# A change to a kernel

A Trainium2 kernel in raw Bass. Each change is traced through the code before it is run; then its result is given, and at the end why.

## The inputs

From the reference program:

~~~python
kernel_name = 'mk_vit_tower_d2_tok_img1024_r4_d8ce14'
~~~

The reference program's inputs, by name, type and shape:

~~~text
x: float32 [16, 3, 96, 96]
L0_tok_W_lin: float32 [256, 768]
L0_tok_b_lin: float32 [256]
L0_tok_class_token: float32 [1, 1, 256]
L0_tok_position_embeddings: float32 [1, 37, 256]
L0_attn_w_q: float32 [256, 1024]
L0_attn_w_k: float32 [256, 1024]
L0_attn_w_v: float32 [256, 1024]
L0_attn_w_o: float32 [1024, 256]
L0_attn_rel_bias_table: float32 [32, 16]
L0_ffn_router_w: float32 [7, 256]
L0_ffn_w_gate: float32 [7, 256, 1024]
L0_ffn_w_up: float32 [7, 256, 1024]
L0_ffn_w_down: float32 [7, 1024, 256]
L0_ffn_sw_gate: float32 [1, 256, 1024]
L0_ffn_sw_up: float32 [1, 256, 1024]
L0_ffn_sw_down: float32 [1, 1024, 256]
L1_attn_W_delta: float32 [256, 256]
L1_attn_b_delta: float32 [256]
L1_attn_W_value: float32 [256, 256]
L1_attn_b_value: float32 [256]
L1_ffn_W_r: float32 [256, 256]
L1_ffn_W_k: float32 [256, 256]
L1_ffn_W_v: float32 [256, 256]
L1_ffn_mu_r: float32 [256]
L1_ffn_mu_k: float32 [256]
~~~

## The kernel

This version passes the check below. Parts that the changes do not touch are left out, as marked.

~~~python
import math
from contextlib import ExitStack
import numpy as np
import concourse.bass as bass
from concourse import mybir
F32 = mybir.dt.float32
F32R = mybir.dt.float32r
ACT = mybir.ActivationFunctionType
ALU = mybir.AluOpType
AX = mybir.AxisListType
P = 128
B = 16
# ... lines 13 to 28 left out
HID = 1024
KH = HID // P
# ... lines 31 to 49 left out
SP = SLOTS // ST
W1 = KD * HID
# ... lines 52 to 66 left out
BACK = KH * C - FRONT
# ... lines 68 to 73 left out
def vit_tower(nc, blocks, par, const, table, w_q, w_k, w_v, w_o, w_gate, w_up, w_down, w_l1, out):
    ctx = ExitStack()
    with ctx:
# ... lines 77 to 80 left out
        ws = sb("w_stage", 3 * W1)
# ... lines 82 to 101 left out
        wh = sb("w_hi", 3 * W1, F32R)
        wl = sb("w_lo", 3 * W1, F32R)
# ... lines 104 to 144 left out
        gh_h, gh_l = cr[:, 0:KH * SLOTS], cr[:, KH * SLOTS:2 * KH * SLOTS]
        G, R = KD * SLOTS, ST * D
        r0 = 2 * KH * SLOTS
        def xg(e):
            o = 2 * KH * SLOTS + (e % 2) * 2 * R
            return cr[:, o:o + G], cr[:, o + R:o + R + G]
        yw = 2 * KH * SLOTS + (E % 2) * 2 * R
# ... lines 152 to 175 left out
        L1AT = (HID // 2, HID + HID // 2, W1 + HID // 2, W1 + HID + HID // 2)
        def last_w(i, k, m):
            o = (L1AT[i] if i < 4 else 2 * W1 + KH // 2 * D) + k * D + m * P
            return ws[:, o:o + P]
# ... lines 180 to 194 left out
        s = {n: sem(n) for n in (
# ... lines 196 to 198 left out
            "v_mm v_ev_act v_ev_dve q_mm k_mm q_ev k_ev sc_mm sc_ev maxed shifted expd summed recip normed "
# ... lines 200 to 210 left out
        d_w = [sem(f"d_w{i}") for i in range(3)]
        w_hi = [sem(f"w_hi{i}") for i in range(3)]
        w_lo = [sem(f"w_lo{i}") for i in range(3)]
        HALVES = ("g0", "u0", "g1", "u1")
        PARTS = HALVES + ("dn",)
        d_e = {n: sem(f"d_{n}") for n in PARTS}
# ... lines 217 to 230 left out
        def piece(a, n, rows=KH):
            if n == "dn":
                return a[:, 2 * W1:2 * W1 + rows * D]
            return pat(a[:], (n[0] == "u") * W1 + int(n[1]) * (HID // 2), [HID, KD], [1, HID // 2])
        def tokens(t):
            return min(P, N - t * P)
        def columns(a, p, h):
            return pat(a[:], p * W1 + h * (INNER // 2), [INNER, KD], [1, INNER // 2])
        def unit(u):
            return (u // KH, u % KH) if u < KH else (1, u - KH + KH * C - FRONT if u < FRONT else u - FRONT)
# ... lines 241 to 271 left out
        def _(sp):
# ... lines 273 to 287 left out
            def part(p):
                return ws[:, p * W1:(p + 1) * W1]
            def rows(w, k):
                return w.rearrange("(k p) n -> p k n", p=P)
            sp.dma_start(part(2).rearrange("p (k n) -> p k n", k=KD), rows(w_v, KD)).then_inc(d_w[2], 16)
            sp.dma_start(part(1).rearrange("p (k n) -> p k n", k=KD), rows(w_k, KD)).then_inc(d_w[1], 16)
            sp.dma_start(part(0).rearrange("p (k n) -> p k n", k=KD), rows(w_q, KD)).then_inc(d_w[0], 16)
            sp.dma_start(cb[:, CB_ID:CB], const[:, CB_ID:CB]).then_inc(s["d_const"], 16)
            sp.wait_ge(s["bias_ev"], 1)
            sp.dma_start(brows.rearrange("h (q r) -> h q r", r=REL),
                         pat(bias_t, 0, [0, MR], [1, REL])).then_inc(s["d_brows"], 16)
            sp.wait_ge(s["d_brows"], 16)
            sp.wait_ge(s["gap_set"], 1)
            for b2 in range(2):
                sp.dma_start(bias[b2 * RT:b2 * RT + MR, :].rearrange("q (h k) -> q h k", k=T),
                             bass.AP(brows.tensor, brows.offset + T - 1, [[REL - 1, MR], [MR * REL, HEADS], [1, T]])
                             ).then_inc(s["d_bias"], 16)
            sp.wait_ge(w_lo[2], 1)
            sp.wait_ge(s["up_lo"], 1)
            sp.wait_ge(s["v_mm"], 1)
            sp.dma_start(part(2).rearrange("p (k n) -> p k n", k=HP), rows(w_o, HP)).then_inc(d_w[2], 16)
            def evicted(g):
                sp.wait_ge(s["v_ev_act"], g + 1)
                sp.wait_ge(s["v_ev_dve"], g + 1)
            def move(c, pair, to, rows):
                sp.dma_start(v_all[to:to + rows.shape[0], pair * INNER:(pair + 1) * INNER], rows).then_inc(d_vm[c], 16)
            def evicted_rows(g, r0, n):
                return v_rows_of(V_PAIR[g], r0, n) if V_PAIR[g] is not None else sq[r0:r0 + n, 0:INNER]
            def move_torn(g, i):
                r = torn(i)
                move(1, 6, r.start, evicted_rows(g, 3 * T, r.stop - r.start))
            evicted(0)
            move(0, 1, 0, evicted_rows(0, T, MR))
            evicted(1)
            move(0, 2, VR - MR, evicted_rows(1, T2 - MR, MR))
            sp.wait_ge(s["ln_lo"], 2)
            gather_tokens(3, (3 * T, 2 * T), (8 * T, T), (TORN * T + torn(2).start, T - torn(2).start))
            gather_tokens(4, (13 * T, 3 * T), (TORN * T + torn(1).start, GIVEN))
            sp.wait_ge(s["gap_set"], 4)
            evicted(2)
            move(1, 4, VR - MR, evicted_rows(2, T2 - MR, MR))
            move_torn(2, 0)
            evicted(3)
            move(0, 1, T2, evicted_rows(3, 0, MR))
            move(0, 2, 0, evicted_rows(3, T, MR))
            move(1, 4, 0, evicted_rows(3, T2, MR))
            move_torn(3, 2)
            evicted(4)
            move_torn(4, 1)
            move(1, 6, VR - MR, evicted_rows(4, T2 - MR, MR))
            def load(n, e, rows=KH):
                x = e % NX
                if n == "dn":
                    sp.dma_start(piece(ws, n, rows).rearrange("p (k n) -> p k n", k=rows),
                                 w_down[x].rearrange("(k p) n -> p k n", p=P)[:, 0:rows, :]).then_inc(d_e[n], 16)
                else:
                    w, j = (w_gate if n[0] == "g" else w_up), int(n[1])
                    sp.dma_start(piece(ws, n),
                                 w[x].rearrange("(k p) n -> p k n", p=P)[:, :, j * (HID // 2):(j + 1) * (HID // 2)]
                                 ).then_inc(d_e[n], 16)
            def fill_rows(i):
                sp.dma_start(xrows[i * FILL:(i + 1) * FILL, :].rearrange("(p r) n -> p (r n)", p=SP)
                             .rearrange("p (a b) -> p a b", b=2 * D),
                             pat(blank[0:SP, :], 0, [0, FILL // SP // 2], [1, 2 * D])).then_inc(s["d_zero"], 16)
            def reload(n, e, rows=KH):
                sp.wait_ge(lo_e[n], e)
                load(n, e, rows)
            sp.wait_ge(s["const_set"], 4)
            fill_rows(0)
            sp.wait_ge(w_lo[0], 1)
            sp.wait_ge(s["up_lo"], 3)
            sp.wait_ge(s["sc_ev"], 5)
            load("g0", 0)
            sp.wait_ge(s["sc_ev"], 6)
            fill_rows(1)
            sp.wait_ge(w_lo[1], 1)
            sp.wait_ge(s["sc_ev"], 7)
            load("u0", 0)
            sp.wait_ge(s["sc_ev"], 8)
            fill_rows(2)
            sp.wait_ge(s["sc_ev"], 9)
            load("g1", 0)
            sp.wait_ge(s["sc_ev"], 10)
            fill_rows(3)
# ... lines 372 to 379 stand in the diff
                reload(n, 1)
            reload("dn", 1)
            sp.wait_ge(s["d_rows"], 16 * 2 * TT)
            sp.dma_start(pat(x_rows[0:SP, :], 0, [D, ST], [1, D]), slot_rows(xrows, 0)).then_inc(s["d_x1"], 16)
            sp.dma_start(pat(x_rows[0:SP, :], R, [(E - 1) * D, ST], [1, (E - 1) * D]),
                         slot_rows(xrows, 1, E - 1)).then_inc(s["d_x2"], 16)
            for n in HALVES:
                reload(n, 2)
            for e in range(2, E):
                reload("dn", e)
                for n in HALVES:
                    reload(n, e + 1)
            reload("dn", E)
            reload("g0", NX)
            reload("u0", NX)
            sp.wait_ge(lo_e["g1"], NX)
            sp.wait_ge(lo_e["u1"], NX)
            sp.dma_start(pat(ws[:], L1AT[0], [HID, 4], [1, KD * D]),
                         w_l1[:, 0:4 * KD * D].rearrange("p (i n) -> p i n", i=4)).then_inc(s["d_l1"], 16)
            reload("dn", NX, KH // 2)
            sp.dma_start(ws[:, 2 * W1 + KH // 2 * D:2 * W1 + KH // 2 * D + KD * D],
                         w_l1[:, 4 * KD * D:L1W]).then_inc(s["d_l1"], 16)
            def send(m0, m1, c):
                sp.dma_start(out.rearrange("(m p) n -> p m n", p=P)[:, m0:m1, c * NC:(c + 1) * NC],
                             chunk(tmp[5], c)[:, m0:m1, :]).then_inc(s["d_out"], 16)
            sp.wait_ge(s["out0_ok"], KD)
            send(0, KD, 0)
            sp.wait_ge(s["out0_ok"], KD + 1)
            send(0, 1, 1)
            sp.wait_ge(s["out_ok"], 1)
            send(1, KD, 1)
            sp.wait_ge(s["d_out"], 16 * 3)
        @block.gpsimd
        def _(pool):
            g = nc.gpsimd
            g.memset(zero[:], 0.0).then_inc(s["const_set"], 1)
            g.memset(ones[:], 1.0 / D).then_inc(s["const_set"], 1)
            g.memset(eps[:], EPS).then_inc(s["const_set"], 1)
            for a in (xnf, xh, xl):
                g.memset(pat(a[:], N, [NT, KD], [1, NT - N]).bitcast(F32), 0.0).then_inc(s["pad_set"], 1)
            g.memset(bias[0:QR, :], 0.0).then_inc(s["gap_set"], 1)
            g.memset(sreg[0:QR, 0:3 * SC], 0.0).then_inc(s["gap_set"], 1)
            g.memset(blank[0:SP, :], 0.0).then_inc(s["const_set"], 1)
            for pair in (PPC + 1, PPC + 2):
                g.memset(v_all[0:VR, pair * INNER:(pair + 1) * INNER], 0.0).then_inc(s["gap_set"], 1)
            def half_low(n, e):
                pool.wait_ge(hi_e[n], e + 1)
                for k in range(KD):
                    o = W1 + k * HID + int(n[1]) * (HID // 2)
                    r = slice(o, o + HID // 2)
                    w = g.tensor_tensor(wl[:, r], ws[:, r], wh[:, r].bitcast(F32), ALU.subtract)
                w.then_inc(lo_e[n], 1)
            def down_low(e, rows=KH):
                pool.wait_ge(hi_e["dn"], e + 1)
                for k in range(0, rows, 2):
                    r = slice(2 * W1 + k * D, 2 * W1 + (k + 2) * D)
                    w = g.tensor_tensor(wl[:, r], ws[:, r], wh[:, r].bitcast(F32), ALU.subtract)
                w.then_inc(lo_e["dn"], 1)
            for p in (2, 1, 0):
                h = 0 if p == 2 else 1
                pool.wait_ge(w_hi[p], 2)
                if p == 1:
                    pool.wait_ge(s["ln_lo"], 2)
                for k in range(KD):
                    o = p * W1 + k * INNER + h * (INNER // 2)
                    r = slice(o, o + INNER // 2)
                    w = g.tensor_tensor(wl[:, r], ws[:, r], wh[:, r].bitcast(F32), ALU.subtract)
                w.then_inc(s["up_lo"], 1)
            for t in range(2 * HP + 1):
                if t < 2 * HP:
                    pool.wait_ge(s["maxed"], t + 1)
                    sc = tiles8(t)
                    g.tensor_tensor(sc, sc, pat(stat[0:QR, :], (t % 3) * 24, [1, 8], [0, T]),
                                    ALU.subtract).then_inc(s["shifted"], 1)
                if t >= 1:
                    u = t - 1
                    pool.wait_ge(s["recip"], u + 1)
                    sc = tiles8(u)
                    g.tensor_tensor(sc, sc, pat(stat[0:QR, :], (u % 3) * 24 + 16, [1, 8], [0, T]),
# ... lines 459 to 465 stand in the diff
            half_low("u0", 0)
            pool.wait_ge(hi_e["u1"], 1)
            for k in range(KD):
                if k == 1:
                    pool.wait_ge(s["gate_mul"], 1)
                r = slice(W1 + k * HID + HID // 2, W1 + (k + 1) * HID)
                w = g.tensor_tensor(wl[:, r], ws[:, r], wh[:, r].bitcast(F32), ALU.subtract)
            w.then_inc(lo_e["u1"], 1)
            pool.wait_ge(s["d_zero"], 80)
            for t in range(TT):
                pool.wait_ge(s["rows_set"], 1 if t < TA else 2)
                pool.wait_ge(s["xt_ok"], (1, 1, 2, 2, 3)[t])
                n = tokens(t)
                for k in range(2):
                    g.indirect_dma_start(xrows, bass.IndirectOffsetOnAxis(ap=row_i[0:n, k * TT + t:k * TT + t + 1], axis=0),
                                         xt_f[0:n, t * D:(t + 1) * D], None).then_inc(s["d_rows"], 16)
            half_low("u0", 1)
            half_low("u1", 1)
            down_low(1)
            pool.wait_ge(s["count_set"], 1)
            with pool.If(pool.value_load(count_i[0:1, 0:1]) <= HELD):
                for e in range(1, E):
                    half_low("u0", e + 1)
                    half_low("u1", e + 1)
                    down_low(e + 1)
                def fetch(t):
                    n = tokens(t)
                    for k, o in ((0, back0), (1, back1)):
                        g.indirect_dma_start(o[0:n, t * D:(t + 1) * D], None, yrows[:, :],
                                             bass.IndirectOffsetOnAxis(ap=row_i[0:n, k * TT + t:k * TT + t + 1], axis=0)
                                             ).then_inc(d_back[t], 16)
                pool.wait_ge(d_y[0], 16 * (E // 2))
                pool.wait_ge(d_y[1], 16 * (E // 2))
                for t in range(TT - 1):
                    fetch(t)
                pool.wait_ge(s["yw_hi"], ST)
                fetch(TT - 1)
            with pool.Else():
                def dense_expert(e):
                    def weigh(u):
                        pool.wait_ge(s["gate_mul"], e * 16 + (u + 1 - BACK))
                        pool.wait_ge(s["hid_lo"], e * 16 + (u - 1 - BACK))
                        g.tensor_tensor(wprod_b[:, (u % 2) * NC:(u % 2 + 1) * NC],
                                        prod_b[:, (u % 2) * NC:(u % 2 + 1) * NC],
                                        cbe[:, (u // 8) * NC:(u // 8 + 1) * NC], ALU.mult).then_inc(s["weighted"], 1)
                    def low(u):
                        pool.wait_ge(s["hid_hi"], e * 16 + (u + 1 - BACK))
                        g.tensor_tensor(hid_l[:, (u % 4) * NC:(u % 4 + 1) * NC],
                                        wprod_b[:, (u % 2) * NC:(u % 2 + 1) * NC],
                                        hid_h[:, (u % 4) * NC:(u % 4 + 1) * NC].bitcast(F32),
                                        ALU.subtract).then_inc(s["hid_lo"], 1)
                    weigh(0)
                    for u in range(1, 16):
                        weigh(u)
                        low(u - 1)
                    low(15)
                for i in range(2):
                    g.memset(wprod_b[:, i * NC:(i + 1) * NC], 0.0).then_inc(s["weighted"], 1)
                pool.wait_ge(s["cb_ev"], 2 * E)
                pool.wait_ge(s["weighted"], 2)
                def weighted_expert(e):
                    g.tensor_copy(cbe, cbc[:, bass.ds((e - 1) * N, N)]).then_inc(s["cbe_set"], 1)
                    pool.wait_ge(s["cbe_set"], e)
                    dense_expert(e)
                weighted_expert(1)
                with pool.Fori(2, NX) as e:
                    half_low("u0", e)
                    half_low("u1", e)
                    weighted_expert(e)
                g.memset(small[:, 16:17], 0.0).then_inc(s["xg_mm"], E - 1)
                half_low("u0", NX)
                down_low(NX, KH // 2)
            for c in range(C):
                for m in range(KD):
                    pool.wait_ge(s["ln_xn"], 8 + 2 * c + m)
                    g.tensor_scalar(pat(tmp[4], m * N + c * NC, [T, BC], [1, T]),
                                    pat(xnf[:], m * XW + c * BC * (T + 1), [T + 1, BC], [1, T]),
                                    small[:, 4 + m:5 + m], None, ALU.mult).then_inc(s["mixr_mul"], 1)
            for i, (m, c) in enumerate(MC[:3]):
                r = slice(m * N + c * NC, m * N + (c + 1) * NC)
                pool.wait_ge(s["gated"], i + 1)
                g.tensor_tensor(tmp[5][:, r], hT[:, r], tmp[2][:, r], ALU.add).then_inc(s["out0_ok"], 1)
        @block.scalar
        def _(act):
            a = nc.scalar
# ... lines 551 to 558 stand in the diff
            for k in range(FULL, KF):
                act.wait_ge(d_patch[k], 16)
                a.activation(wh[:, k * D:(k + 1) * D], wlin_s(k), ACT.Copy).then_inc(s["tok_hi"], 1)
                a.activation(patch_h[:, patch_at(k, 0)], patch_s(k, 0), ACT.Copy).then_inc(s["tok_hi"], 1)
            for k in range(FULL, KF):
                act.wait_ge(d_late[k // (KF // C)], 16)
                a.activation(patch_h[:, patch_at(k, 1)], patch_s(k, 1), ACT.Copy).then_inc(s["tok_hi"], 1)
            def preload(func, j):
                a.activation(small[:, 8 + j:9 + j], eps[:, 0:1], func)
            def square(L, c):
                if (L, c) in FINE:
                    for m in range(KD):
                        act.wait_ge(s["ln_xc"], centred(L, c) + m + 1)
                        a.activation(rows_of(sq, c, m), rows_of(xc, c, m), ACT.Square).then_inc(s["ln_sq"], 1)
                else:
                    act.wait_ge(s["ln_xc"], centred(L, c) + 1)
                    a.activation(chunk(sq[:], c), chunk(xc[:], c), ACT.Square).then_inc(s["ln_sq"], 1)
            def root(L, c):
                r = rstd[:, c * NC:(c + 1) * NC]
                act.wait_ge(s["ln_var"], 2 * L + c + 1)
                a.activation(r, var_bank(L, c), ACT.Ln, bias=eps[:, 0:1]).then_inc(s["ln_log"], 1)
                act.wait_ge(s["ln_log"], 2 * L + c + 1)
                a.activation(r, r, ACT.Exp, scale=-0.5).then_inc(s["ln_rs"], 1)
            def high(L, c):
                act.wait_ge(s["ln_xn"], 2 * L + c + 1)
                a.activation(chunk(xh[:], c, NT), chunk(xnf[:], c, NT), ACT.Copy).then_inc(s["ln_hi"], 1)
            def v_evac(g):
                act.wait_ge(s["v_mm"], 2 * g + 1)
                a.activation(v_half(g, 0), ps[0:V_ROWS[g], v_bank(g, 0), :], ACT.Copy).then_inc(s["v_ev_act"], 1)
            act.wait_ge(s["const_set"], 3)
            act.wait_ge(s["pad_set"], 3)
            square(0, 0)
            columns_high(2, 1)
            root(0, 0)
            columns_high(2, 0)
            high(0, 0)
            columns_high(1, 0)
            act.wait_ge(s["tok_mm"], 4)
            columns_high(0, 0)
            v_evac(0)
            columns_high(1, 1)
            square(0, 1)
            columns_high(0, 1)
            v_evac(1)
            root(0, 1)
            high(0, 1)
            def q_evac(n):
                hp, c = n // 2, n % 2
                act.wait_ge(s["q_mm"], n + 1)
                if hp >= 2:
                    act.wait_ge(s["sc_mm"], 2 * hp - 2)
                a.activation(qb[:, (hp % 2) * NT + c * NC:(hp % 2) * NT + (c + 1) * NC], bank(qk_bank(n), NC),
                             ACT.Copy).then_inc(s["q_ev"], 1)
            def k_evac(n):
                hp, c = n // 2, n % 2
                act.wait_ge(s["k_mm"], n + 1)
                if hp >= 2:
                    act.wait_ge(s["sc_mm"], 2 * hp - 2)
                a.activation(kb[:, (hp % 2) * N + c * NC:(hp % 2) * N + (c + 1) * NC], bank(qk_bank(n) + 1, NC),
                             ACT.Copy).then_inc(s["k_ev"], 1)
            for n in range(2):
                q_evac(n)
                k_evac(n)
            for t in range(2 * HP + 2):
                if t >= 2:
                    v = t - 2
                    act.wait_ge(s["pt_mm"], v + 1)
                    if v >= 2:
                        act.wait_ge(s["ctx_mm"], v - 1)
                    a.activation(pat(ptb[0:VR, :], (v % 2) * NC, [T, 8], [1, T]),
                                 pat(ps[0:VR, 2, :], 0, [RT, 8], [1, T]), ACT.Copy).then_inc(s["pt_ev"], 1)
                if t == 1:
                    v_evac(4)
# ... lines 632 to 640 stand in the diff
                if t == 0:
                    v_evac(2)
                    v_evac(3)
                if t >= 2:
# ... lines 645 to 656 stand in the diff
            square(1, 0)
            root(1, 0)
            high(1, 0)
            preload(ACT.Silu, 7)
            act.wait_ge(s["wo_mm"], 4)
            shared_down_high(0, s["dn0_hi"])
            def silu(e, u):
                done = 0 if isinstance(e, int) and e == 0 else e * 16 - BACK
                act.wait_ge(s["gu_mm"], done + (u + 1))
                if not (isinstance(e, int) and e == 0 and u < 2):
                    act.wait_ge(s["gate_mul"], done + (u - 1))
                a.activation(silu_b[:, (u % 2) * NC:(u % 2 + 1) * NC], bank(2 * (u % 2), NC),
                             ACT.Silu).then_inc(s["silu_ok"], 1)
            def shared_high(u):
                act.wait_ge(s["gate_mul"], u + 1)
                if u >= 4:
                    act.wait_ge(s["dn_mm"], u - 3)
                a.activation(hid_h[:, (u % 4) * NC:(u % 4 + 1) * NC], prod_b[:, (u % 2) * NC:(u % 2 + 1) * NC],
                             ACT.Copy).then_inc(s["hid_hi"], 1)
            def tokens_copy(i):
                n0, n1, b, o = XT[i]
                act.wait_ge(s["xt_mm"], i + 1)
                a.activation(xt_f[:, n0 * P:n1 * P], bank(b, (n1 - n0) * P, o), ACT.Copy).then_inc(s["xt_ok"], 1)
            for u in range(FRONT):
                silu(0, u)
                if u == 0:
                    shared_high(0)
                    square(1, 1)
                    tokens_copy(0)
                if u == 1:
                    log_exp_tables()
                    root(1, 1)
                    shared_high(1)
                    preload(ACT.Silu, 7)
                if u == 2:
                    high(1, 1)
                    shared_down_high(1, hi_e["dn"])
                if u in (4, 6):
                    tokens_copy(u // 2 - 1)
                if u >= 2:
                    shared_high(u)
                if u in (7, 8):
                    piece_high(("g0", "u0")[u - 7], 1)
            def weight_exponentials():
                act.wait_ge(s["rt_shift"], 1)
                a.activation(ex, ex, ACT.Exp).then_inc(s["rt_exp"], 1)
            def rows_high(e):
                act.wait_ge(s["xg_mm"], e)
                a.activation(xg(e)[0], turned(e), ACT.Copy).then_inc(s["g_xh"], 1)
            rows_high(1)
            act.wait_ge(s["gu_mm"], FRONT)
            piece_high("g1", 1)
            piece_high("u1", 1)
            act.wait_ge(s["dn_mm"], FRONT)
            piece_high("dn", 1)
            def back_silu(i):
                act.wait_ge(s["b_mm"], i + 1)
                a.activation(silu_k[:, (i % 2) * NC:(i % 2 + 1) * NC], bank(2 * (i % 2), NC),
                             ACT.Silu).then_inc(s["b_silu"], 1)
            def back_high(i):
                act.wait_ge(s["b_mul"], i + 1)
                a.activation(bh_h[:, i * NC:(i + 1) * NC], prod_k[:, (i % 2) * NC:(i % 2 + 1) * NC],
                             ACT.Copy).then_inc(s["b_hi"], 1)
            def scale_second(t):
                n = tokens(t)
                act.wait_ge(d_back[t], 32)
                a.activation(back1[0:n, t * D:(t + 1) * D], back1[0:n, t * D:(t + 1) * D], ACT.Copy,
                             scale=tok_w[0:n, TT + t:TT + t + 1]).then_inc(s["r_scaled"], 1)
            def back():
                back_silu(0)
                back_silu(1)
                for i in range(BACK):
                    back_high(i)
                    if i + 2 < BACK:
                        back_silu(i + 2)
            def dense_expert(e):
                def high(u):
                    act.wait_ge(s["weighted"], e * 16 + (u - 13))
                    act.wait_ge(s["dn_mm"], e * 16 + (u - 3 - BACK))
                    a.activation(hid_h[:, (u % 4) * NC:(u % 4 + 1) * NC], wprod_b[:, (u % 2) * NC:(u % 2 + 1) * NC],
                                 ACT.Copy).then_inc(s["hid_hi"], 1)
# ... lines 738 to 743 left out
            with act.If(act.value_load(count_i[0:1, 0:1]) <= HELD):
                def gathered_expert(e):
# ... lines 746 to 750 left out
                    def high(i):
                        act.wait_ge(s["g_mul"], x * 4 + (i + 1))
                        a.activation(gh_h[:, i * G:(i + 1) * G], prod_g[:, (i % 2) * G:(i % 2 + 1) * G],
                                     ACT.Copy).then_inc(s["g_hi"], 1)
# ... lines 755 to 776 left out
                    if final:
                        act.wait_ge(s["slot_ok"], 2)
                        for st in range(ST):
                            a.activation(yw_h[0:SP, st * D:(st + 1) * D], bank(4 + st, D)[0:SP, :], ACT.Copy,
                                         scale=slot_w[0:SP, st:st + 1]).then_inc(s["yw_hi"], 1)
                        scale_second(2)
                        piece_high("dn", NX, KH // 2)
# ... lines 784 to 787 left out
                    a.activation(y_s[0:SP, o:o + D], bank(4, D)[0:SP, :], ACT.Copy).then_inc(s["y_ok"], 1)
                    act.wait_ge(s["y_ok"], 2 * e)
                    act.dma_start(slot_rows(yrows, x), pat(y_s[0:SP, :], o, [D, ST], [1, D])).then_inc(d_y[e % 2], 16)
                    piece_high("dn", e + 1)
# ... lines 792 to 804 left out
            with act.Else():
                def all_high(e):
# ... lines 807 to 810 left out
                    piece_high("dn", e)
# ... lines 812 to 820 left out
                piece_high("dn", NX, KH // 2)
# ... lines 822 to 825 left out
            def delta(c, m):
# ... lines 827 to 832 left out
                a.activation(tmp[2][:, r], tmp[0][:, r], ACT.Copy, scale=-1.0, bias=1.0).then_inc(s["ra_sig"], 1)
            def previous(c, m):
                act.wait_ge(s["ln_xn"], 8 + 2 * c + m)
                a.activation(pat(tmp[1], m * N + c * NC, [T, BC], [1, T]),
                             pat(xnf[:], m * XW + c * BC * (T + 1), [T + 1, BC], [1, T]),
                             ACT.Copy, scale=small[:, 6 + m:7 + m]).then_inc(s["mix_mul"], 1)
# ... lines 839 to 874 left out
        def _(dve):
# ... lines 876 to 883 left out
            def columns_low(p, h, ready):
                dve.wait_ge(w_hi[p], ready)
                sub(columns(wl, p, h), columns(ws, p, h), columns(wh, p, h)).then_inc(w_lo[p], 1)
# ... lines 887 to 890 left out
            for k in range(FULL, KF):
                r = slice(k * D, (k + 1) * D)
                dve.wait_ge(s["tok_hi"], 2 * (k - FULL) + 1)
                sub(wl[:, r], wlin_s(k), wh[:, r]).then_inc(s["tok_lo"], 1)
# ... lines 895 to 958 left out
            for t in range(2 * HP + 3):
                if t < 2 * HP:
# ... lines 961 to 964 left out
                    v.tensor_tensor(pat(sreg[0:QR, :], (t % 3) * SC, [4 * T2, 2], [T2, 4], [1, T]),
                                    pat(ps[0:QR, 0, :], 0, [512, 2], [T, 4], [1, T]),
                                    pat(bias[0:QR, :], 2 * hp * T, [T, 2], [0, 4], [1, T]),
                                    ALU.add).then_inc(s["sc_ev"], 1)
                    dve.wait_ge(s["sc_ev"], t + 1)
# ... lines 970 to 988 left out
            def piece_low(n, e):
                dve.wait_ge(hi_e[n], e + 1)
                sub(piece(wl, n), piece(ws, n), piece(wh, n)).then_inc(lo_e[n], 1)
# ... lines 992 to 996 left out
            def shared_down_low(i, ready, done):
                h = slice(2 * W1 + i * W1 // 2, 2 * W1 + (i + 1) * W1 // 2)
                dve.wait_ge(ready, 1)
                sub(wl[:, h], ws[:, h], wh[:, h]).then_inc(done, 1)
# ... lines 1001 to 1090 left out
            for u in range(FRONT):
# ... lines 1092 to 1115 left out
                if u == 4:
                    shared_down_low(1, hi_e["dn"], lo_e["dn"])
# ... lines 1118 to 1122 left out
                if u == 10:
                    dve.wait_ge(s["dn_mm"], KH)
# ... lines 1125 to 1167 left out
            with dve.If(dve.value_load(count_i[0:1, 0:1]) <= HELD):
# ... lines 1169 to 1184 left out
                def gathered_expert(e):
# ... lines 1186 to 1220 left out
                    if final:
# ... lines 1222 to 1231 left out
                        dve.wait_ge(hi_e["dn"], NX + 1)
                        sub(piece(wl, "dn", KH // 2), piece(ws, "dn", KH // 2),
                            piece(wh, "dn", KH // 2)).then_inc(lo_e["dn"], 1)
# ... lines 1235 to 1267 left out
            with dve.Else():
# ... lines 1269 to 1282 left out
                with dve.Fori(2, NX) as e:
                    for n in ("g0", "g1"):
                        piece_low(n, e)
                    dve.wait_ge(hi_e["dn"], e + 1)
                    sub(piece(wl, "dn"), piece(ws, "dn"), piece(wh, "dn")).then_inc(lo_e["dn"], 1)
# ... lines 1288 to 1373 left out
        def _(pe):
# ... lines 1375 to 1396 left out
            def embed(k, c):
                for m in range(KD):
# ... lines 1399 to 1401 left out
                    else:
                        w_ = slice(k * D + m * P, k * D + (m + 1) * P)
                        w = three(o, wh[:, w_], wl[:, w_], patch_h[:, patch_at(k, c)], patch_l[:, patch_at(k, c)],
# ... lines 1405 to 1427 left out
            def value_full(g, n):
                for k in range(KD):
                    o = k * NT + V_FIRST[g] * T
                    w = mm(ps[0:V_ROWS[g], v_bank(g, n), :], xnf[:, o:o + V_ROWS[g]],
                           ws[:, 2 * W1 + k * INNER + n * 512:2 * W1 + k * INNER + (n + 1) * 512],
                           start=(k == 0), stop=(k == KD - 1))
                w.then_inc(s["v_mm"], 1)
            def value(g, n):
                if g >= 2:
                    pe.wait_ge(s["v_ev_act"] if n == 0 else s["v_ev_dve"], g)
                for k in range(KD):
                    x_h, x_l = v_tokens(g, k)
                    w_ = slice(2 * W1 + k * INNER + n * 512, 2 * W1 + k * INNER + (n + 1) * 512)
                    w = three(ps[0:V_ROWS[g], v_bank(g, n), :], x_h, x_l, wh[:, w_], wl[:, w_], k == 0, k == KD - 1)
                w.then_inc(s["v_mm"], 1)
            pe.wait_ge(d_w[2], 16)
# ... lines 1444 to 1455 left out
            def project(hp, c, j):
# ... lines 1457 to 1461 left out
                for k in range(KD):
                    w_ = slice(j * W1 + k * INNER + hp * P, j * W1 + k * INNER + (hp + 1) * P)
                    x_ = slice(k * NT + c * NC, k * NT + (c + 1) * NC)
                    w = three(bank(qk_bank(n) + j, NC), wh[:, w_], wl[:, w_], xh[:, x_], xl[:, x_], k == 0, k == KD - 1)
# ... lines 1466 to 1473 left out
            def output(m, c, k0, k1):
                for k in range(k0, k1):
                    w_ = slice(2 * W1 + k * D + m * P, 2 * W1 + k * D + (m + 1) * P)
                    x_ = slice(k * N + c * NC, k * N + (c + 1) * NC)
                    w = three(bank(6 - 2 * c + m, NC), wh[:, w_], wl[:, w_], ctx_h[:, x_], ctx_l[:, x_],
# ... lines 1479 to 1483 left out
            for t in range(2 * HP + 2):
                if t < 2 * HP:
# ... lines 1486 to 1488 left out
                    if t >= 1:
                        pe.wait_ge(s["sc_ev"], t)
# ... lines 1491 to 1556 left out
            def gate_up(e, u):
                shared = isinstance(e, int) and e == 0
                c, j = unit(u) if shared else (u // KH, u % KH)
                if not (shared and u < 2):
                    pe.wait_ge(s["gate_mul"], u - 1 if shared else e * 16 + (u - 1 - BACK))
                for q in range(2):
                    for k in range(KD):
                        w_ = slice(q * W1 + k * HID + j * P, q * W1 + k * HID + (j + 1) * P)
                        x_ = slice(k * NT + c * NC, k * NT + (c + 1) * NC)
                        w = three(bank(2 * (u % 2) + q, NC), wh[:, w_], wl[:, w_], xh[:, x_], xl[:, x_],
                                  k == 0, k == KD - 1)
                w.then_inc(s["gu_mm"], 1)
            def down(e, u, first=False):
                shared = isinstance(e, int) and e == 0
                c, j = unit(u) if shared else (u // KH, u % KH)
                pe.wait_ge(s["hid_lo"], u + 1 if shared else e * 16 + (u + 1 - BACK))
                x_ = slice((u % 4) * NC, (u % 4 + 1) * NC)
                for m in range(KD):
                    w_ = slice(2 * W1 + j * D + m * P, 2 * W1 + j * D + (m + 1) * P)
                    w = three(bank(4 + 2 * c + m, NC), wh[:, w_], wl[:, w_], hid_h[:, x_], hid_l[:, x_],
                              first, shared and u == KH - 1)
# ... lines 1578 to 1626 left out
            for u in range(2, FRONT):
                if u == KH // 2:
                    half_ready(1, 0)
                if u == KH:
# ... lines 1631 to 1639 left out
                if u == 6:
                    pe.wait_ge(lo_e["dn"], 1)
                if u == KH + 2:
# ... lines 1643 to 1646 left out
                down(0, u - 2, first=u - 2 in (0, KH))
# ... lines 1648 to 1651 left out
            def back_gate_up(i):
                if i >= 2:
                    pe.wait_ge(s["b_mul"], i - 1)
                for q in range(2):
                    for k in range(KD):
                        w_ = slice(q * W1 + k * HID + i * P, q * W1 + k * HID + (i + 1) * P)
                        x_ = slice(k * NT + NC, k * NT + 2 * NC)
                        w = three(bank(2 * (i % 2) + q, NC), wh[:, w_], wl[:, w_], xh[:, x_], xl[:, x_],
                                  k == 0, k == KD - 1)
                w.then_inc(s["b_mm"], 1)
            def back_down(j):
                if j == 0:
                    pe.wait_ge(lo_e["dn"], NX + 1)
                pe.wait_ge(s["b_lo"], j + 1)
                for m in range(KD):
                    w_ = slice(2 * W1 + j * D + m * P, 2 * W1 + j * D + (m + 1) * P)
                    x_ = slice(j * NC, (j + 1) * NC)
                    w = three(bank(6 + m, NC), wh[:, w_], wl[:, w_], bh_h[:, x_], bh_l[:, x_],
# ... lines 1670 to 1678 left out
            def dense_expert(e):
# ... lines 1680 to 1683 left out
                for u in range(2, 16):
                    gate_up(e, u)
                    if u == 2:
                        pe.wait_ge(lo_e["dn"], e + 1)
# ... lines 1688 to 1736 left out
            with pe.If(pe.value_load(count_i[0:1, 0:1]) <= HELD):
# ... lines 1738 to 1763 left out
                def gathered_expert(e):
                    x = e - 1
                    x_h, x_l = xg(e)
                    def gate_up(i):
# ... lines 1768 to 1771 left out
                        for jj in range(2):
                            j = 2 * i + jj
                            for q in range(2):
                                for k in range(KD):
                                    w_ = slice(q * W1 + k * HID + j * P, q * W1 + k * HID + (j + 1) * P)
                                    x_ = slice(k * SLOTS, (k + 1) * SLOTS)
                                    w = three(ps[:, 2 * (i % 2) + jj, q * SLOTS:(q + 1) * SLOTS], wh[:, w_], wl[:, w_],
                                              x_h[:, x_], x_l[:, x_], k == 0, k == KD - 1)
                        w.then_inc(s["g_mm"], 1)
                    def down(i):
                        pe.wait_ge(s["g_lo"], x * 4 + (i + 1))
                        for j in (2 * i, 2 * i + 1):
                            w_ = slice(2 * W1 + j * D, 2 * W1 + (j + 1) * D)
                            for st in range(ST):
                                h_ = slice(j * SLOTS + st * SP, j * SLOTS + (st + 1) * SP)
                                w = three(bank(4 + st, D)[0:SP, :], gh_h[:, h_], gh_l[:, h_], wh[:, w_], wl[:, w_],
                                          j == 0, j == KH - 1)
# ... lines 1789 to 1809 left out
                    pe.wait_ge(lo_e["dn"], e + 1)
# ... lines 1811 to 1880 left out
def kernel(**inputs):
# ... lines 1882 to 1894 left out
    arrays = {
# ... lines 1896 to 1903 left out
        "w_down": np.concatenate([x["L0_ffn_sw_down"], x["L0_ffn_w_down"]]),
# ... lines 1905 to 1916 left out
~~~

## The check

Each version is built for the chip and then run in the instruction-level simulator with its race detector on. The run must end, and the outputs must be finite and agree with the reference within bounds. A version can fail by a data race, a semaphore race, a deadlock, NaN or inf, wrong values, a read of memory that it has not written, or a refusal by the build. The simulator fills memory that was never written with NaN and refuses most reads of bytes that still belong to an earlier tile.

## Change 1, to the kernel above

~~~diff
--- before.py
+++ after.py
@@ -372,8 +372,11 @@
             sp.wait_ge(s["sc_ev"], 11)
             load("u1", 0)
             sp.wait_ge(w_lo[2], 2)
-            sp.wait_ge(s["sc_ev"], 13)
-            load("dn", 0)
+            for i in range(2):
+                sp.wait_ge(s["sc_ev"], 12 + 2 * i)
+                sp.dma_start(ws[:, 2 * W1 + i * W1 // 2:2 * W1 + (i + 1) * W1 // 2].rearrange("p (k n) -> p k n", k=KH // 2),
+                             w_down[0].rearrange("(k p) n -> p k n", p=P)[:, i * KH // 2:(i + 1) * KH // 2, :]
+                             ).then_inc(d_e["dn"], 16)
             sp.wait_ge(s["sc_ev"], 15)
             sp.dma_start(slot_rows(yrows, E - 1, 2), pat(blank[0:SP, :], 0, [0, ST], [1, 2 * D])).then_inc(s["d_zero"], 16)
             for n in HALVES:
@@ -459,7 +462,7 @@
                                     ALU.mult).then_inc(s["normed"], 1)
                 if 4 <= t < 8:
                     r = slice(2 * W1 + (t - 4) * W1 // 4, 2 * W1 + (t - 3) * W1 // 4)
-                    pool.wait_ge(w_hi[2], 3)
+                    pool.wait_ge(w_hi[2], t - 1)
                     w = g.tensor_tensor(wl[:, r], ws[:, r], wh[:, r].bitcast(F32), ALU.subtract)
                     if t == 7:
                         w.then_inc(w_lo[2], 1)
@@ -551,8 +554,10 @@
             def log_exp_tables():
                 a.preload_act_table_set("natural_log_exp_and_others")
             log_exp_tables()
-            def w_high(p, n):
-                a.activation(wh[:, p * W1:p * W1 + n], ws[:, p * W1:p * W1 + n], ACT.Copy).then_inc(w_hi[p], 1)
+            def output_high(i):
+                r = slice(2 * W1 + i * W1 // 4, 2 * W1 + (i + 1) * W1 // 4)
+                act.wait_ge(d_w[2], 32)
+                a.activation(wh[:, r], ws[:, r], ACT.Copy).then_inc(w_hi[2], 1)
             def columns_high(p, h):
                 act.wait_ge(d_w[p], 16)
                 a.activation(columns(wh, p, h), columns(ws, p, h), ACT.Copy).then_inc(w_hi[p], 1)
@@ -632,9 +637,6 @@
                 if t + 2 < 2 * HP:
                     q_evac(t + 2)
                     k_evac(t + 2)
-                if t == 3:
-                    act.wait_ge(d_w[2], 32)
-                    w_high(2, W1)
                 if t < 2 * HP:
                     act.wait_ge(s["shifted"], t + 1)
                     a.activation(tiles8(t), tiles8(t), ACT.Exp).then_inc(s["expd"], 1)
@@ -645,12 +647,14 @@
                     act.wait_ge(s["ctx_mm"], v + 1)
                     hp, c = v // 2, v % 2
                     a.activation(context_of(ctx_h, hp, c), context_banks(), ACT.Copy).then_inc(s["ctx_hi"], 1)
+                if 3 <= t < 7:
+                    output_high(t - 3)
             def piece_high(n, e, rows=KH):
-                act.wait_ge(d_e[n], e * 16 + 16)
+                act.wait_ge(d_e[n], e * 16 + (32 if n == "dn" else 16))
                 a.activation(piece(wh, n, rows), piece(ws, n, rows), ACT.Copy).then_inc(hi_e[n], 1)
             def shared_down_high(i, done):
                 h = slice(2 * W1 + i * W1 // 2, 2 * W1 + (i + 1) * W1 // 2)
-                act.wait_ge(d_e["dn"], 16)
+                act.wait_ge(d_e["dn"], 32)
                 a.activation(wh[:, h], ws[:, h], ACT.Copy).then_inc(done, 1)
             for n in ("g0", "u0", "u1", "g1"):
                 piece_high(n, 0)
~~~

### Trace

1. The hunks in the diff's order.
 - SP: `load("dn", 0)` becomes two DMAs into halves of ws part 2, paced by `sc_ev` 12 and 14, each adding 16 to `d_e["dn"]`.
 - Pool: quarter t-4 of the low part waits `w_hi[2]` at t-1 in place of 3.
 - Act: `w_high` goes; `output_high(i)` copies a quarter of ws part 2 into wh and increments `w_hi[2]`.
 - Act loop: the copy at t == 3 with its wait `d_w[2]` 32 goes.
 - Act loop end: `output_high(t - 3)` for t = 3..6; thresholds on `d_e["dn"]` rise by 16 in `piece_high` and `shared_down_high`.

2. Sizes. `gather` of the constants: `rows(w_k, KD)` fills a part of `W1 = KD * HID` columns, and `piece` for "dn" covers `KH * D` columns with KH = 8. Part 2 is also read by `output` as `k * D + m * P` and by value as `k * INNER + n * 512` with two values of n, so INNER = 1024. With W1 = KH * D and HID = 1024, D = 128 * KD. The DMA for half i takes columns `2 * W1 + i * W1 // 2`, which Python reads as (i * W1) // 2: offsets 0 and W1/2, each KH/2 = 4 rows of D. The DRAM side is `[:, i * KH // 2:(i + 1) * KH // 2, :]`, rows 0:4 and 4:8. Row k lands at k * D, which is where `down` reads it. Both sides have shape [128, 4, D], partitions outermost. Legal, and the same bytes as before.

3. Are the new `d_e["dn"]` counts right on every trip? Load 0 gives 32. `reload("dn", 1)` adds 16, giving 48; `piece_high("dn", 1)` waits 1*16+32 = 48. Trip e = 2: 64 against 64. The last, `piece_high("dn", NX, KH // 2)`, waits NX*16+32, and before it the loads numbered 0..E and then NX are issued; the old threshold NX*16+16 held with load 0 worth 16, and both sides grew by 16. The Else branch calls the same function, so its register expression grows alike. The halves "g0" and so on keep 16.

4. Two DMAs in flight share one semaphore, against which the Trainium skill warns: a partial count does not say which DMA landed. Does any printed wait use a partial count? `shared_down_high` waits 32 for both i, which is the whole of both DMAs. Could the next dn load fill the count instead? `reload("dn", 1)` waits `lo_e["dn"]` 1, incremented by `shared_down_low(1, hi_e["dn"], lo_e["dn"])`, itself after `shared_down_high(1, hi_e["dn"])`, after the wait for 32. The count of 32 can only come from these two DMAs. Closed.

5. Is ws part 2 free when the first half arrives at `sc_ev` 12 rather than 13? SP first passes `sp.wait_ge(w_lo[2], 2)`. One increment is DVE's from `columns_low`; SP already waited for `w_lo[2]` 1 before the w_o load. The other is Pool's at t == 7, on the last of four subtractions. The last reads of w_o in ws are those Pool subtractions and the four Act copies; Pool at t = 7 waits `w_hi[2]` 6, the fourth Act copy. `value_full` read ws before `v_mm` 1, waited for before the w_o load. So `sc_ev` only paces, and DVE alone increments it in the printed lines. Pool's quarters 0..2 carry no increment of their own; each Q7 core takes its own 16 partitions of every instruction in order, and completion of the last one covers all eight cores, so the single increment stands for all four.

6. `w_hi[2]` by hand. `columns_high(2, 1)` gives 1, `columns_high(2, 0)` gives 2. Act t=3: quarter 0, value 3. t=4: 4. t=5: 5. t=6: 6. Pool t=4 waits 3 and uses `W1 // 4` quarter 0; t=5 waits 4, quarter 1; t=7 waits 6, quarter 3. Quarter and count agree each trip. The older waits (`pool.wait_ge(w_hi[p], 2)` and `columns_low` with its ready) lie at 2 or below and cannot be met early by the new increments, since Act's queue is strict FIFO and the quarters come after both column copies.

7. Does a quarter overwrite wh that PE or Pool still reads? The old copy stood in trip t = 3 before the exponential; the new ones stand at the end of trips 3..6, later on the same queue, so they keep every Act wait that preceded the old copy. The removed wait `d_w[2]` 32 is inside `output_high`, so ws holds w_o. That DMA was itself issued after `up_lo` 1 and `w_lo[2]` 1, so the low-part readers of the old wh are done. On the wl side Pool now starts no earlier than before. Operands are SBUF F32 to F32R Copy on Act, as before.

8. Can the finer waits form a cycle? Pool t=4 first issues shifted 5 and normed 4, then waits for Act's end of t=3. Act t=3 needs shifted 4 (Pool t=3) and the context of a tile about two back: with v = t-2 = 1, normed 2 (Pool t=2). Pool t=7 issues shifted 8 and normed 7, then waits for Act's end of t=6, which needs shifted 7 and the context of v = 4, resting on normed 5 from Pool t=5. Pool t=5 emits that before its own wait for value 4, at Act t=4. No trip needs a Pool result behind the wait concerned.

9. The new edge is that `w_lo[2]` 2 now depends through `w_hi[2]` 6, too, on the Act context copy of t = 6, hence `ctx_mm` 5. Could PE block on `w_lo[2]` 2 before issuing that context product? PE's wait sits in left-out lines. Before the change it already had to follow sc_mm 8, needed for Pool t = 7's `maxed` 8, and pt_mm 5, needed for Act t = 6's exponential. No printed line puts it ahead of the context of tile 4.

10. Stale readers of the second half: `output` reads wh and wl after Pool's t = 7 increment, which follows all four quarters. `shared_down_high` overwrites wh part 2 only after `wo_mm` 4. `w_high` has no remaining printed caller, since its one call was removed.

11. Weighing. No fault survives. The riskiest access is the early dn DMA over ws while Act copies w_o from it by quarters; the chain `w_hi[2]` 6, Pool's t == 7 increment and `sp.wait_ge(w_lo[2], 2)` closes it. Left-out PE lines carry the remaining doubt. The forecast is a pass.

Verdict before the run: it passes the check (chance of passing: 88 in 100).

### Result

The version passed the check. It also gave the right result on a Trainium2 chip.

## Why change 1 passed

A near version failed with a semaphore race:

~~~text
SemaphoreRace: Activation (I-1017) waits for semaphore $238 d_dn >= 16, which can be met by SP (I-125) (incremented it to 16) and also by SP (I-127) (incremented it to 32): on hardware the wait may pass after either.
~~~

From that version to this one:

~~~diff
--- before.py
+++ after.py
@@ -655,5 +655,5 @@
             def shared_down_high(i, done):
                 h = slice(2 * W1 + i * W1 // 2, 2 * W1 + (i + 1) * W1 // 2)
-                act.wait_ge(d_e["dn"], 16 * (i + 1))
+                act.wait_ge(d_e["dn"], 32)
                 a.activation(wh[:, h], ws[:, h], ACT.Copy).then_inc(done, 1)
             for n in ("g0", "u0", "u1", "g1"):
~~~

The place most open to breaking is the pair of DMAs that now fill the dn part. Both end in `.then_inc(d_e["dn"], 16)`, and SP issues the second without waiting for the first to land. `act.wait_ge(d_e["dn"], 32)` in `shared_down_high` keeps it right: 32 is reached only when both have landed in full.

The near version differs in that line alone. It waited `16 * (i + 1)`, so 16 for i = 0. Its message names Activation I-1017 waiting for `d_dn >= 16`, with SP I-125 and I-127 as the increments; these are likely the two half loads. The rule is the Trainium skill's on DMA semaphores: two DMAs in flight on one semaphore can fill an intermediate count together, so 16 does not show that the first half landed. The message states the same for the checker.

No later load can supply the 32. `reload("dn", 1)` waits for `lo_e["dn"]` at 1, which follows `shared_down_high(1, hi_e["dn"])`. From then on load 0 counts 32 and each further load 16, which `e * 16 + (32 if n == "dn" else 16)` matches. The bytes written over are released by `sp.wait_ge(w_lo[2], 2)`; `sc_ev` only sets the pace there.

The trace in hindsight. The forecast was right. Step 4 decided it: it asked whether any wait uses a partial count of the shared semaphore, which is the near version's fault. Step 3's counts recount correctly: loads 0 to NX, with load 0 worth 32, give NX * 16 + 32.



Steps 6, 8 and 9 rest partly on left-out lines: the callers of `columns_low`, PE's work between `normed` and `ctx_mm`, and PE's wait for `w_lo[2]`. Step 7 asks about PE readers of wh but names only the low-part readers. The pass shows no deadlock and no race reported there, which settles step 9's doubt about PE's order for this build.

To carry over. When one load is split into two DMAs that add to the same semaphore while both are in flight, check that every wait on it asks for the full sum of both, and that each later threshold counts the extra increment.
